# Re-tiling of the token MLP's hidden dimension into full 128-row blocks with a split remainder, and unrolling of the tensor engine's attention-round loop

A Trainium2 kernel in raw Bass, reviewed for correctness before it was run.

## The reference

~~~python
import numpy as np
import jax
import jax.numpy as jnp
def _softmax(x, axis=-1):
    return jax.nn.softmax(x, axis=axis)
def _gelu(x):
    return jax.nn.gelu(x, approximate=True)
def _silu(x):
    return jax.nn.silu(x)
def _sigmoid(x):
    return jax.nn.sigmoid(x)
def _layernorm(x, axis=-1, eps=1e-05):
    m = jnp.mean(x, axis=axis, keepdims=True)
    v = jnp.var(x, axis=axis, keepdims=True)
    return (x - m) / jnp.sqrt(v + eps)
def _scatter_add(tgt, idx, src, axis=0):
    return tgt.at[idx].add(src)
def _segment_sum(src, seg, n):
    return jax.ops.segment_sum(src, seg, n)
kernel_name = 'mk_audio_tower_d1_tok_audfeat512_r4_236433'
def setup_inputs(seed: int=0):
    np.random.seed(seed)
    _w = jnp.asarray
    def _rec_inputs():
        import jax
        import jax.numpy as jnp
        _rk = jax.random.key(seed)
        x = -0.0003702 + 0.999946 * jax.random.normal(jax.random.fold_in(_rk, 1), (16, 64, 750), jnp.float32)
        return x
    x = _rec_inputs()
    def _L0_tok_setup():
        import jax, jax.numpy as jnp
        import numpy as np
        PATCH_SIZE = 200
        EMBED_DIM = 128
        IN_FEATURES = 2 * (PATCH_SIZE // 2 + 1)
        HIDDEN = 4 * IN_FEATURES
        key = jax.random.key(seed)
        k_x, k_w1, k_b1, k_w2, k_b2 = jax.random.split(key, 5)
        scale1 = 1.0 / np.sqrt(IN_FEATURES)
        scale2 = 1.0 / np.sqrt(HIDDEN)
        return {'x': jax.random.normal(k_x, (64, 64, 1000), dtype=jnp.float32), 'w1': jax.random.normal(k_w1, (IN_FEATURES, HIDDEN), dtype=jnp.float32) * scale1, 'b1': jax.random.normal(k_b1, (HIDDEN,), dtype=jnp.float32) * scale1, 'w2': jax.random.normal(k_w2, (HIDDEN, EMBED_DIM), dtype=jnp.float32) * scale2, 'b2': jax.random.normal(k_b2, (EMBED_DIM,), dtype=jnp.float32) * scale2}
    _L0_tok_all = _L0_tok_setup()
    _L0_tok_in = {k: v for k, v in _L0_tok_all.items() if k in ('w1', 'b1', 'w2', 'b2')}
    del _L0_tok_all
    def _L0_attn_setup():
        import jax, jax.numpy as jnp
        import numpy as np
        HEADS = 8
        DIM_HEAD = 64
        SCALE = DIM_HEAD ** (-0.5)
        DIM = 128
        INNER = HEADS * DIM_HEAD
        def sparsemax(z):
            n = z.shape[-1]
            z_sorted = jnp.flip(jnp.sort(z, axis=-1), axis=-1)
            cssv = jnp.cumsum(z_sorted, axis=-1)
            r = jnp.arange(1, n + 1, dtype=z.dtype)
            support = 1.0 + r * z_sorted > cssv
            k = jnp.sum(support, axis=-1, keepdims=True)
            tau = (jnp.take_along_axis(cssv, k - 1, axis=-1) - 1.0) / k.astype(z.dtype)
            return jnp.maximum(z - tau, 0.0)
        key = jax.random.key(seed)
        k1, k2, k3, k4 = jax.random.split(key, 4)
        B, N = (2, 512)
        x = jax.random.normal(k1, (B, N, DIM), dtype=jnp.float32)
        W_qkv = jax.random.normal(k2, (DIM, 3 * INNER), dtype=jnp.float32) * DIM ** (-0.5)
        W_out = jax.random.normal(k3, (INNER, DIM), dtype=jnp.float32) * INNER ** (-0.5)
        b_out = jax.random.normal(k4, (DIM,), dtype=jnp.float32) * 0.02
        return {'x': x, 'W_qkv': W_qkv, 'W_out': W_out, 'b_out': b_out}
    _L0_attn_all = _L0_attn_setup()
    _L0_attn_in = {k: v for k, v in _L0_attn_all.items() if k in ('W_qkv', 'W_out', 'b_out')}
    del _L0_attn_all
    def _L0_ffn_setup():
        import jax, jax.numpy as jnp
        import numpy as np
        B, T, D = (4, 2048, 128)
        E, F, CAP = (8, 512, 1024)
        key = jax.random.key(seed)
        ks = jax.random.split(key, 6)
        s = 0.02
        return {'x': jax.random.normal(ks[0], (B, T, D), dtype=jnp.float32), 'Wr': jax.random.normal(ks[1], (D, E), dtype=jnp.float32) * s, 'W1': jax.random.normal(ks[2], (E, D, F), dtype=jnp.float32) * s, 'b1': jax.random.normal(ks[3], (E, F), dtype=jnp.float32) * s, 'W2': jax.random.normal(ks[4], (E, F, D), dtype=jnp.float32) * s, 'b2': jax.random.normal(ks[5], (E, D), dtype=jnp.float32) * s}
    _L0_ffn_all = _L0_ffn_setup()
    _L0_ffn_in = {k: v for k, v in _L0_ffn_all.items() if k in ('Wr', 'W1', 'b1', 'W2', 'b2')}
    del _L0_ffn_all
    return {'x': x, 'L0_tok_w1': _L0_tok_in['w1'], 'L0_tok_b1': _L0_tok_in['b1'], 'L0_tok_w2': _L0_tok_in['w2'], 'L0_tok_b2': _L0_tok_in['b2'], 'L0_attn_W_qkv': _L0_attn_in['W_qkv'], 'L0_attn_W_out': _L0_attn_in['W_out'], 'L0_attn_b_out': _L0_attn_in['b_out'], 'L0_ffn_Wr': _L0_ffn_in['Wr'], 'L0_ffn_W1': _L0_ffn_in['W1'], 'L0_ffn_b1': _L0_ffn_in['b1'], 'L0_ffn_W2': _L0_ffn_in['W2'], 'L0_ffn_b2': _L0_ffn_in['b2']}
def reference(x, L0_tok_w1, L0_tok_b1, L0_tok_w2, L0_tok_b2, L0_attn_W_qkv, L0_attn_W_out, L0_attn_b_out, L0_ffn_Wr, L0_ffn_W1, L0_ffn_b1, L0_ffn_W2, L0_ffn_b2):
    import jax
    import jax.numpy as jnp
    def _L0_tok_ref(x, w1, b1, w2, b2):
        import jax, jax.numpy as jnp
        import numpy as np
        PATCH_SIZE = 200
        EMBED_DIM = 128
        IN_FEATURES = 2 * (PATCH_SIZE // 2 + 1)
        HIDDEN = 4 * IN_FEATURES
        B, C, T = x.shape
        P = PATCH_SIZE
        pad = -T % P
        if pad:
            x = jnp.pad(x, ((0, 0), (0, 0), (0, pad)))
            T = T + pad
        S = T // P
        xp = x.reshape(B, C, S, P)
        fr = jnp.fft.rfft(xp, axis=-1)
        feats = jnp.concatenate([jnp.abs(fr), jnp.angle(fr)], axis=-1)
        h = jax.nn.gelu(feats @ w1 + b1, approximate=False)
        out = h @ w2 + b2
        return out.reshape(B, C * S, EMBED_DIM)
    def _L0_attn_ref(x, W_qkv, W_out, b_out):
        import jax, jax.numpy as jnp
        import numpy as np
        HEADS = 8
        DIM_HEAD = 64
        SCALE = DIM_HEAD ** (-0.5)
        DIM = 128
        INNER = HEADS * DIM_HEAD
        def sparsemax(z):
            n = z.shape[-1]
            z_sorted = jnp.flip(jnp.sort(z, axis=-1), axis=-1)
            cssv = jnp.cumsum(z_sorted, axis=-1)
            r = jnp.arange(1, n + 1, dtype=z.dtype)
            support = 1.0 + r * z_sorted > cssv
            k = jnp.sum(support, axis=-1, keepdims=True)
            tau = (jnp.take_along_axis(cssv, k - 1, axis=-1) - 1.0) / k.astype(z.dtype)
            return jnp.maximum(z - tau, 0.0)
        B, N, _ = x.shape
        qkv = x @ W_qkv
        q, k, v = jnp.split(qkv, 3, axis=-1)
        def to_heads(t):
            return t.reshape(B, N, HEADS, DIM_HEAD).transpose(0, 2, 1, 3)
        q, k, v = (to_heads(q), to_heads(k), to_heads(v))
        sim = jnp.einsum('bhid,bhjd->bhij', q, k) * SCALE
        attn = sparsemax(sim)
        out = jnp.einsum('bhij,bhjd->bhid', attn, v)
        out = out.transpose(0, 2, 1, 3).reshape(B, N, INNER)
        return out @ W_out + b_out
    def _L0_ffn_ref(x, Wr, W1, b1, W2, b2):
        import jax, jax.numpy as jnp
        import numpy as np
        B, T, D = (4, 2048, 128)
        E, F, CAP = (8, 512, 1024)
        Bb, Tt, Dd = x.shape
        N = Bb * Tt
        C = min(CAP, N)
        x_flat = x.reshape(N, Dd)
        logits = x_flat @ Wr
        probs = jax.nn.softmax(logits, axis=0)
        vals, idx = jax.lax.top_k(probs.T, C)
        selected = x_flat[idx]
        h = jax.nn.gelu(jnp.einsum('ecd,edf->ecf', selected, W1) + b1[:, None, :], approximate=False)
        out_e = jnp.einsum('ecf,efd->ecd', h, W2) + b2[:, None, :]
        weighted = vals[..., None] * out_e
        output = jnp.zeros_like(x_flat).at[idx.reshape(-1)].add(weighted.reshape(-1, Dd))
        return output.reshape(Bb, Tt, Dd)
    h = _L0_tok_ref(x, L0_tok_w1, L0_tok_b1, L0_tok_w2, L0_tok_b2)
    h = h + _L0_attn_ref(_layernorm(h, axis=-1), L0_attn_W_qkv, L0_attn_W_out, L0_attn_b_out)
    h = h + _L0_ffn_ref(_layernorm(h, axis=-1), L0_ffn_Wr, L0_ffn_W1, L0_ffn_b1, L0_ffn_W2, L0_ffn_b2)
    return h
_drawn_inputs = setup_inputs
def setup_inputs(seed=0):
    import zlib
    import numpy as np
    out = dict(_drawn_inputs(seed))
    spreads = {}
    factors = {'L0_tok_b1': 6.599,
     'L0_tok_b2': 8.0,
     'L0_attn_b_out': 8.0,
     'L0_ffn_Wr': 64.0,
     'L0_ffn_W1': 64.0,
     'L0_ffn_b1': 64.0,
     'L0_ffn_W2': 64.0,
     'L0_ffn_b2': 64.0}
    for name, (base, spread) in spreads.items():
        noise = np.random.default_rng([zlib.crc32(name.encode()), seed]).standard_normal(out[name].shape)
        drawn = base * np.exp(spread * noise) if base else spread * noise
        out[name] = jnp.asarray(drawn.astype(out[name].dtype))
    for name, factor in factors.items():
        out[name] = (out[name] * factor).astype(out[name].dtype)
    return out
~~~

## The kernel before

This version passed the check below.

Parts that the change does not touch are left out, as marked.

~~~python
import math
from contextlib import ExitStack
import numpy as np
import concourse.bass as bass
from concourse import mybir
ds = bass.ds
class Tally:
    def __init__(self, sem):
        self.sem, self.base, self.k = sem, 0, 0
    def up(self, n=1):
        self.k += n
        return self.base + self.k
    def now(self):
        return self.base + self.k
    def enter(self, i, start, per):
        self.start, self.per, self.outer = start, per, self.base + self.k
        self.base, self.k = self.outer + (i - start) * per, 0
    def leave(self, trips):
        assert self.k == self.per, (self.k, self.per)
        self.base, self.k = self.outer + trips * self.per, 0
class Counts:
    def __init__(self, sems):
# ... lines 23 to 25 left out
    def job(self, s):
        return s, self.t[f"slot{s}"].up()
    def enter(self, i, start, per):
        self.loop = per
        for n, k in per.items():
            self.t[n].enter(i, start, k)
    def leave(self, trips):
        for n in self.loop:
            self.t[n].leave(trips)
PLAN = [("score", 4), ("turn", 0), ("out", 1), ("turn", 1), ("relu", 2), ("score", 5), ("mix", 0),
# ... lines 36 to 41 left out
NO_JOB = ("mix", "relu", "relu next", "magnitudes", "half phases")
BEFORE = ("hid", "emb", "col1", "qk", "v", "next", "relu next")
AFTER = (("out", 1), ("col2", 0), ("logit", 0))
START = [("first", 0), ("first", 3), ("first", 2), ("first", 1), ("magnitudes", 3), ("emb", 0), ("col1", 0),
         ("qk", 0), ("qk", 1), ("qk", 2), ("qk", 3), ("next", 0), ("next", 2), ("next", 1), ("hid", 0),
         ("v", 1), ("half phases", 2), ("half phases", 3), ("v", 0), ("next", 3), ("relu next", 0),
         ("hid", 1), ("relu next", 1), ("hid", 2), ("hid", 3), ("emb", 1)]
END = [("out", 1), ("col2", 0), ("logit", 0)]
STEPS = [("residual", 1), ("second norm", 0), ("largest", 2), ("thresholds", 2), ("largest", 3), ("settle", 2),
# ... lines 51 to 53 left out
STEPS_BEFORE = tuple((s, d) for s in ("largest", "thresholds", "settle") for d in (0, 1))
STEPS_AFTER = (("residual", 1), "second norm")
def steps(skip=()):
    return [(step, n) for step, n in STEPS
            if not (skip and (AFTER[0] in skip and (step in STEPS_AFTER or (step, n) in STEPS_AFTER)
                              or "next" in skip and (step, n) in STEPS_BEFORE
                              or "emb" in skip and step in ("embeddings", "first norm")))]
def walk(c, plan, skip=()):
    at = 0
    for kind, n in plan:
        job = None
        if kind not in NO_JOB:
            if kind not in skip and (kind, n) not in skip:
                job = c.job(at % 3)
            at += 1
        elif kind == "mix" and n % 4 == 0:
            c.heads = c.job(3)
        if kind not in skip and (kind, n) not in skip:
            yield kind, n, job
def per_round(rounds):
    n = {f"slot{s}": 0 for s in range(4)}
    at = 0
    for kind, k in PLAN:
        if kind not in NO_JOB:
            n[f"slot{at % 3}"] += rounds
            at += 1
        elif kind == "mix" and k % 4 == 0:
            n["slot3"] += rounds
    return n
def audio_tower(nc, x, tok_w1, tok_b1, tok_w2, tok_b2, w_qkv, w_out, b_out, w_r, e_w1, e_b1, e_w2, e_b2,
                cos_c, sin_c, out):
    f32, bf16, i32 = mybir.dt.float32, mybir.dt.bfloat16, mybir.dt.int32
    ALU, ACT, AX = mybir.AluOpType, mybir.ActivationFunctionType, mybir.AxisListType
    RMAX, RADD = bass.bass_isa.ReduceOp.max, bass.bass_isa.ReduceOp.add
    P = 128
    B, CH, T = x.shape
    PATCH = 200
    S = -(-T // PATCH)
    BINS = PATCH // 2 + 1
    HALF = PATCH // 2
    HID = tok_w1.shape[1]
    D = tok_w2.shape[1]
    MT = 7
    MW = -(-HID // MT)
    MS = [min(MW, HID - MW * m) for m in range(MT)]
    ROWS = B * CH
    PARTS = ROWS * S // 1024
    NTOK = ROWS * S
    NT = NTOK // P
    G = NTOK // 512
    SEQ = NTOK // B
    HEADS, DH = 8, 64
    INNER = HEADS * DH
    E = w_r.shape[1]
    F = e_w1.shape[2]
    CAP = min(1024, NTOK)
    CT = CAP // P
    EPS = 1e-5
    TINY = 1e-36
    SIGN, PI_BITS = -2147483648, 0x40490FDB
    LOWEST = -3.0e38
    rows2 = nc.dram_tensor("rows2", (NTOK, D), f32, kind="Internal").ap()
    ctx = ExitStack()
    with ctx:
        def sb(name, shape, dt=f32):
            return ctx.enter_context(nc.sbuf_tensor(name, shape, dt))
        def carve(name, words):
            area = sb(name, [P, words])
            def stage(start=0):
                at = [start]
# ... lines 124 to 144 left out
        even_t = cut([BINS, 1024])
        odd_t = cut([HALF - 1, 1024])
        re_sq = cut([BINS, 1024])
        im_sq = cut([BINS, 1024])
        cosb = cut([BINS, BINS])
        sinb = cut([HALF - 1, BINS])
        cut = front(16384)
        re = [cut([BINS, 1024]) for i in range(2)]
        im = [cut([BINS, 1024]) for i in range(2)]
        pi_im = cut([BINS, 1024])
        mag_sq = cut([BINS, 1024])
        den = cut([BINS, 1024])
        cut = back()
        f_mag = cut([BINS, NTOK])
        f_ang = cut([BINS, NTOK])
        f_cor = cut([BINS, NTOK])
        w1m = sb("w1m", [BINS, HID])
        w1a = sb("w1a", [BINS, HID])
        b1c = sb("b1c", [MW, MT])
        w2t = sb("w2t", [MW, MT, D])
        b2b = sb("b2b", [P, D])
        bob = sb("bob", [P, D])
        wqkv = sb("wqkv", [P, 3 * INNER])
        wo = sb("wo", [P, INNER // P, D])
        wr = sb("wr", [P, E])
        h = sb("h", [P, NT, D])
        hid = sb("hid", [MW, MT, 512])
        stats = sb("stats", [P, 4, 6])
        mv = sb("mv", [P, 4, 2])
        var_eps = sb("var_eps", [P, 4])
        rstd = sb("rstd", [P, 4])
        zero = sb("zero", [P, 1])
        minus_half = sb("minus_half", [P, 4])
        xn = sb("xn", [P, 4, D])
        xn2 = sb("xn2", [P, 4, D])
        cut = front()
        qk = [cut([P, 8, 512]) for i in range(2)]
        v_sb = [cut([P, 4, INNER]) for i in range(2)]
        NS = 8
        sc = [cut([P, 4, SEQ]) for i in range(NS)]
        prob = [cut([P, 4, SEQ]) for i in range(2)]
        o_t = cut([P, 4, SEQ])
        cut = back()
        cut([P, 2 * NTOK])
        sc2 = cut([P, 8, SEQ])
# ... lines 190 to 215 left out
        JB = 8
        BITS = 30
# ... lines 218 to 259 left out
        ps = [ctx.enter_context(nc.psum_tensor(f"ps{i}", [P, 1024], f32)) for i in range(4)]
        names = ["slot0", "slot1", "slot2", "slot3",
                 "full0", "full1", "full2", "full3",
                 "free0", "free1", "free2", "free3",
                 "held", "pool_held",
                 "x_in", "zero_ok", "basis_in", "tok_w_in", "att_w_in", "const", "fold", "fold_used",
                 "re_ok", "im_ok", "sq_ok", "msq_ok",
                 "mag_ok", "den_ok", "ratio_ok", "atan_ok", "feat_ok", "ve_ok", "rstd_ok", "xn_ok",
# ... lines 268 to 271 left out
        sems = {n: None if n.startswith("slot") and n[4:].isdigit() else ctx.enter_context(nc.semaphore(n))
# ... lines 273 to 282 left out
            v.tensor_scalar(var_eps[:, :], mv[:, :, 1], EPS, None, ALU.add).then_inc(sems["ve_ok"], 1)
            v.wait_ge(sems["rstd_ok"], c.up("rstd_ok"))
            for j in range(4):
                last = v.tensor_scalar(to[:, j, :], tiles[:, j, :], mv[:, j, 0:1], rstd[:, j:j + 1],
                                       ALU.subtract, ALU.mult)
            return last
        @block.sync
        def _(sp):
            c = Counts(sems)
            for n in ("free0", "free1", "free2", "free3", "fold_used", "rows_out"):
                sp.sem_inc(sems[n], 1)
            xr = x.rearrange("b c t -> (b c) t")
            with sp.Fori(0, NTOK // 1024) as i:
                sp.wait_ge(sems["fold_used"], i + 1)
                sp.dma_start(x_cur[:, :, 0:T], xr[ds(i * (2 * P), 2 * P), :].rearrange("(t p) n -> p t n", p=P))\
                    .then_inc(sems["x_in"], 16)
            sp.dma_start(w1m[:, :], tok_w1[0:BINS, :]).then_inc(sems["tok_w_in"], 16)
            sp.dma_start(w1a[:, :], tok_w1[BINS:2 * BINS, :]).then_inc(sems["tok_w_in"], 16)
            for m in range(MT):
                sp.dma_start(w2t[0:MS[m], m, :], tok_w2[m * MW:m * MW + MS[m], :]).then_inc(sems["tok_w_in"], 16)
                sp.dma_start(b1c[0:MS[m], m:m + 1], tok_b1[m * MW:m * MW + MS[m]].rearrange("(p a) -> p a", a=1))\
                    .then_inc(sems["tok_w_in"], 16)
            sp.dma_start(b2b[:, :], tok_b2.partition_broadcast(P)).then_inc(sems["tok_w_in"], 16)
            sp.dma_start(bob[:, :], b_out.partition_broadcast(P)).then_inc(sems["tok_w_in"], 16)
            sp.dma_start(wqkv[:, :], w_qkv).then_inc(sems["att_w_in"], 16)
            sp.dma_start(wo[:, :, :], w_out.rearrange("(k p) d -> p k d", p=P)).then_inc(sems["att_w_in"], 16)
            sp.dma_start(wr[:, :], w_r).then_inc(sems["att_w_in"], 16)
            with sp.Fori(0, G) as t:
                c.enter(t, 0, {"xn2_ok": 1})
                sp.wait_ge(sems["xn2_ok"], c.up("xn2_ok"))
                sp.dma_start(rows2[ds(t * 512, 512), :].rearrange("(j p) d -> p j d", p=P),
                             xn2[:, :, :]).then_inc(sems["rows_out"], 16)
                c.leave(G)
            sp.dma_start(out.rearrange("b s d -> (b s) d").rearrange("(j p) d -> p j d", p=P),
                         h[:, :, :]).then_inc(sems["rows_out"], 16)
            with sp.Fori(0, E // 2) as n:
                for p in range(2):
                    e = n * 2
                    sp.wait_ge(sems["ew_used"], e + (p + 1))
                    sp.dma_start(ew1[p][:, :], e_w1[ds(e + p, 1), :, :].rearrange("e d f -> (e d) f"))\
                        .then_inc(sems[f"ew_in{p}"], 16)
                    sp.dma_start(ew2[p][:, :, :], e_w2[ds(e + p, 1), :, :].rearrange("e (k f) d -> f (e k) d", f=P))\
                        .then_inc(sems[f"ew_in{p}"], 16)
                    sp.dma_start(eb1[p][:, :], e_b1[ds(e + p, 1), :].rearrange("e (k f) -> f (e k)", f=P),
                                 allow_slow_non_contiguous=True).then_inc(sems[f"ew_in{p}"], 16)
                    sp.dma_start(eb2[p][:, :], e_b2[ds(e + p, 1), :].partition_broadcast(P))\
                        .then_inc(sems[f"ew_in{p}"], 16)
            sp.wait_ge(sems["y_out"], 16 * E * CT)
        @block.gpsimd
        def _(g):
# ... lines 333 to 337 left out
            g.memset(seg16[:, :, :], 1.0)
            g.iota(iota_r[:, :], [[1, P]], base=0, channel_multiplier=0, allow_small_or_imprecise_dtypes=True)
            g.iota(iota_p[:, :], [[0, 1]], base=0, channel_multiplier=1, allow_small_or_imprecise_dtypes=True)
            g.drain()
            g.affine_select(out=ident[:, :], in_=ident[:, :], compare_op=ALU.not_equal, fill=1.0,
# ... lines 343 to 399 left out
            def gather(e, p):
# ... lines 401 to 403 left out
                for s in range(CT):
                    g.indirect_dma_start(xg[p][:, s, :], None, rows2[:, :],
                                         bass.IndirectOffsetOnAxis(ap=gather_at[p][:, s:s + 1], axis=0))\
                        .then_inc(sems[f"xg_in{p}"], 16)
            def scatter(e, p, first=False):
                g.wait_ge(sems["y_ok"], e + 1)
                if not first:
# ... lines 411 to 430 left out
        def _(a):
# ... lines 432 to 436 left out
            def empty(job, dst, cols, func=ACT.Copy, **kw):
                filled(job)
                s = job[0]
                a.activation(dst, ps[s][:, 0:cols], func, **kw).then_inc(sems[f"free{s}"], 1)
            def columns(i):
                for s, (k, dst) in enumerate(((BINS, even_t), (HALF - 1, odd_t))):
                    filled(c.job(s))
                    for t in range(2):
                        last = a.activation(
                            dst[:, t * 512:(t + 1) * 512].rearrange("k (r s) -> k s r", s=S),
                            ps[s][0:k, t * 512:(t + 1) * 512].rearrange("k (s r) -> k s r", s=S), ACT.Copy)
                    last.then_inc(sems[f"free{s}"], 1)
            def real_imaginary(i):
                if i > 1:
                    a.wait_ge(sems["ratio_ok"], i - 1)
                filled(c.job(2))
                a.activation(re[i % 2][:, :], ps[2][0:BINS, :], ACT.Copy)
                a.drain().then_inc(sems["re_ok"], 1)
                filled(c.job(3))
                a.activation(im[i % 2][:, :], ps[3][0:BINS, :], ACT.Identity, bias=zero[0:BINS, :])
                a.drain().then_inc(sems["im_ok"], 1)
                a.activation(re_sq[:, :], ps[2][0:BINS, :], ACT.Square).then_inc(sems["free2"], 1)
                a.activation(im_sq[:, :], ps[3][0:BINS, :], ACT.Square).then_inc(sems["free3"], 1)
                a.drain().then_inc(sems["sq_ok"], 1)
            def magnitudes(i):
                a.wait_ge(sems["msq_ok"], i + 1)
                a.activation(f_mag[:, i * 1024:(i + 1) * 1024], mag_sq[:, :], ACT.Sqrt).then_inc(sems["mag_ok"], 1)
            def half_phases(i):
                a.wait_ge(sems["ratio_ok"], i + 1)
                for t in (2 * i, 2 * i + 1):
                    a.activation(f_ang[:, t * 512:(t + 1) * 512], f_ang[:, t * 512:(t + 1) * 512], ACT.Arctan)\
                        .then_inc(sems["atan_ok"], 1)
            a.wait_ge(sems["zero_ok"], 1)
            columns(0)
            real_imaginary(0)
            for i in range(PARTS - 1):
                columns(i + 1)
                magnitudes(i)
                real_imaginary(i + 1)
                if i:
                    half_phases(i - 1)
            a.wait_ge(sems["tok_w_in"], 16 * (4 + 2 * MT))
            def attention_round(t, p, plan=PLAN, skip=()):
                for kind, n, job in walk(c, plan, skip):
                    if kind in ("first", "hid"):
                        filled(job)
                        for m in range(2 * n, min(2 * n + 2, MT)):
                            last = a.activation(hid[0:MS[m], m, :], ps[job[0]][0:MS[m], m % 2 * 512:(m % 2 + 1) * 512],
                                                ACT.Gelu, bias=b1c[0:MS[m], m:m + 1])
                        last.then_inc(sems[f"free{job[0]}"], 1)
                    elif kind == "emb":
                        empty(job, emb[:, :], 512)
                    elif kind == "out":
                        empty(job, att[n][:, :], 2 * D)
                    elif kind == "logit":
                        filled(job)
                        a.activation(lg[:, :, ds((t - 1) * 4, 4)].rearrange("p e j -> p j e"),
                                     ps[job[0]][:, 0:4 * E].rearrange("p (j e) -> p j e", e=E), ACT.Copy)\
                            .then_inc(sems[f"free{job[0]}"], 1)
                    elif kind == "magnitudes":
                        magnitudes(n)
                    elif kind == "half phases":
                        half_phases(n)
                    elif kind == "col1":
                        empty(job, xcur[:, :], 512)
                    elif kind == "col2":
                        empty(job, x2_t[:, :], 512)
                    elif kind == "qk":
                        empty(job, qk[1 - p][:, 2 * n:2 * n + 2, :].rearrange("p a n -> p (a n)"), 1024,
                              scale=DH ** -0.5 if n < 2 else 1.0)
                    elif kind == "v":
                        empty(job, v_sb[1 - p][:, 2 * n:2 * n + 2, :].rearrange("p a n -> p (a n)"), 1024)
                    elif kind in ("score", "next"):
                        empty(job, sc[n][:, :, :].rearrange("p a n -> p (a n)"), 1024)
                    elif kind in ("relu", "relu next"):
                        a.wait_ge(sems["tau_ok"], (t + 1 if kind == "relu next" else t) * 4 + (n // 2 + 1))
                        for r in range(4):
                            a.activation(prob[n % 2][:, r, :], sc[n][:, r, :], ACT.Relu,
                                         bias=minus_tau[:, n // 2, n % 2 * 4 + r:n % 2 * 4 + r + 1])
                        a.drain().then_inc(sems["relu_ok"], 1)
                    elif kind == "turn":
                        empty(job, prob_t[n % 2][:, :, :].rearrange("p a n -> p (a n)"), 1024)
                    elif kind == "mix" and n % 4 == 3:
                        empty(c.heads, o_t[:, :, :].rearrange("p a n -> p (a n)"), 1024)
            attention_round(-1, 1, START)
            attention_round(0, 0, skip=AFTER)
            with a.Fori(0, G // 2 - 2) as r:
                c.enter(r, 0, per_round(2))
                attention_round(r * 2 + 1, 1)
                attention_round(r * 2 + 2, 0)
                c.leave(G // 2 - 2)
            attention_round(G - 3, 1)
            attention_round(G - 2, 0, skip=("hid", "emb"))
            attention_round(G - 1, 1, skip=BEFORE)
            attention_round(G, 0, END)
            a.wait_ge(sems["ex_in"], 1)
            a.activation(pr[:, :, :], lg[:, :, :], ACT.Exp).then_inc(sems["ex_ok"], 1)
            for n, (part, ok) in enumerate(((pr, "pr_ok"), (rest, "rest_ok"))):
                a.wait_ge(sems[ok], 1)
                a.activation(half16[:, :, :], part[:, :, :], ACT.Copy)
# ... lines 537 to 548 left out
            with a.Fori(0, E // 2 - 1) as n:
# ... lines 550 to 553 left out
                c.up("slot3", 4)
                c.leave(E // 2 - 1)
            expert_gelus(E // 2 - 1, 0)
            expert_columns()
            expert_gelus(E // 2 - 1, 1)
        @block.tensor
        def _(t_):
            c = Counts(sems)
            mm = nc.tensor.matmul
            def slot(job):
                c.hidden.pop(job[0], None)
                t_.wait_ge(sems[f"free{job[0]}"], job[1])
                return ps[job[0]]
            def emptied(job):
                t_.wait_ge(sems[f"free{job[0]}"], job[1] + 1)
            def done(job, ins):
                ins.then_inc(sems[f"full{job[0]}"], 1)
            c.hidden = {}
            t_.sem_inc(sems["xg_used"], 2)
            t_.wait_ge(sems["const"], 1)
            with t_.Fori(0, NTOK // 1024) as i:
                c.enter(i, 0, {"fold": 2} | {f"slot{s}": 1 for s in range(4)})
                jobs = [c.job(s) for s in range(4)]
                for s, (src, k) in enumerate(((even, BINS), (odd, HALF - 1))):
                    t_.wait_ge(sems["fold"], c.up("fold"))
                    o = slot(jobs[s])
                    for q in range(2 * S):
                        last = nc.tensor.transpose(o[0:k, q * P:(q + 1) * P], src[:, q, :], ident[:, :])
                    done(jobs[s], last)
                t_.wait_ge(sems["basis_in"], 32)
                for s, basis, cols in ((2, cosb, even_t), (3, sinb, odd_t)):
                    emptied(jobs[s - 2])
                    o = slot(jobs[s])
                    for q in range(2):
                        last = mm(o[0:BINS, q * 512:(q + 1) * 512], basis[:, :], cols[:, q * 512:(q + 1) * 512],
                                  start=True, stop=True)
                    done(jobs[s], last)
                c.leave(NTOK // 1024)
            def attention_round(t, p, plan=PLAN, skip=()):
                qkv, turned, heads = [], {}, {1: (3, c.t["slot3"].now())}
                for kind, n, job in walk(c, plan, skip):
                    if kind in ("first", "hid"):
                        g = t + 1 if kind == "first" else t + 2
                        if n == 0:
                            t_.wait_ge(sems["feat_ok"], g + 1)
                        o = slot(job)
                        c.hidden[job[0]] = job
                        for m in range(2 * n, min(2 * n + 2, MT)):
                            for w, f in ((w1m, f_mag), (w1a, f_ang)):
                                last = mm(o[0:MS[m], m % 2 * 512:(m % 2 + 1) * 512], w[:, m * MW:m * MW + MS[m]],
                                          f[:, ds(g * 512, 512)], start=(w is w1m), stop=(w is w1a))
                        done(job, last)
                    elif kind == "emb":
                        o = slot(job)
                        for gelu in c.hidden.values():
                            emptied(gelu)
                        c.hidden = {}
                        for j in range(4):
                            for m in range(MT):
                                last = mm(o[:, j * D:(j + 1) * D], hid[0:MS[m], m, j * P:(j + 1) * P],
                                          w2t[0:MS[m], m, :], start=(m == 0), stop=(m == MT - 1))
                        done(job, last)
                    elif kind in ("col1", "col2"):
                        src, ok, g = (xn, "xn_ok", t + 2) if kind == "col1" else (xn2, "xn2_ok", t)
                        t_.wait_ge(sems[ok], g)
                        o = slot(job)
                        for j in range(4):
                            last = nc.tensor.transpose(o[:, j * P:(j + 1) * P], src[:, j, :], ident[:, :])
                        done(job, last)
                        if kind == "col1":
                            columns = job
                        else:
                            columns2 = job
                    elif kind == "qk":
                        if n == 0:
                            emptied(columns)
                        o = slot(job)
                        for q in range(2):
                            m = 2 * n + q
                            last = mm(o[:, q * 512:(q + 1) * 512], wqkv[:, m * P:(m + 1) * P], xcur[:, :],
                                      start=True, stop=True)
                        done(job, last)
                        qkv.append(job)
                    elif kind == "v":
                        o = slot(job)
                        for q in range(2):
                            last = mm(o[:, q * 512:(q + 1) * 512], xcur[:, (2 * n + q) * P:(2 * n + q + 1) * P],
                                      wqkv[:, 2 * INNER:3 * INNER], start=True, stop=True)
                        done(job, last)
                        qkv.append(job)
                    elif kind in ("score", "next"):
                        b, hp = divmod(n, 4)
                        z = qk[1 - p if kind == "next" else p]
                        o = slot(job)
                        if kind == "next" and n == 0:
                            for g in {g[0]: g for g in qkv if g[0] != job[0]}.values():
                                emptied(g)
                        for it in range(2):
                            for a_ in range(2):
                                r = slice(a_ * DH, (a_ + 1) * DH)
                                last = mm(o[:, a_ * 512 + it * SEQ:a_ * 512 + (it + 1) * SEQ],
                                          z[r, hp, b * SEQ + it * P:b * SEQ + (it + 1) * P],
                                          z[r, 4 + hp, b * SEQ:(b + 1) * SEQ], start=True, stop=True)
                        done(job, last)
                    elif kind == "turn":
                        t_.wait_ge(sems["relu_ok"], t * 8 + (n + 1))
                        o = slot(job)
                        for a_ in range(2):
# ... lines 662 to 668 left out
                    elif kind == "mix":
# ... lines 670 to 674 left out
                        emptied(turned[n])
                        o = ps[3]
                        for jb in range(2):
                            for a_ in range(2):
                                hd = 2 * hp + a_
                                last = mm(o[a_ * DH:(a_ + 1) * DH, hp * SEQ:(hp + 1) * SEQ],
                                          v_sb[p][:, 2 * b + jb, hd * DH:(hd + 1) * DH],
                                          prob_t[n % 2][:, 2 * a_ + jb, :], start=(jb == 0), stop=(jb == 1))
                        if hp == 3:
                            done(c.heads, last)
                    elif kind == "out":
                        emptied(heads[n])
                        o = slot(job)
                        for it in range(2):
                            for k in range(4):
                                last = mm(o[:, it * D:(it + 1) * D], o_t[:, k, it * P:(it + 1) * P], wo[:, k, :],
                                          start=(k == 0), stop=(k == 3))
                        done(job, last)
                    elif kind == "logit":
                        emptied(columns2)
                        o = slot(job)
                        for j in range(4):
                            last = mm(o[:, j * E:(j + 1) * E], x2_t[:, j * P:(j + 1) * P], wr[:, :],
                                      start=True, stop=True)
                        done(job, last)
            t_.wait_ge(sems["tok_w_in"], 16 * (4 + 2 * MT))
            t_.wait_ge(sems["att_w_in"], 48)
            attention_round(-1, 1, START)
            attention_round(0, 0, skip=AFTER)
            with t_.Fori(0, G // 2 - 2) as r:
                c.enter(r, 0, per_round(2))
                attention_round(r * 2 + 1, 1)
                attention_round(r * 2 + 2, 0)
                c.leave(G // 2 - 2)
            attention_round(G - 3, 1)
            attention_round(G - 2, 0, skip=("hid", "emb"))
            attention_round(G - 1, 1, skip=BEFORE)
            attention_round(G, 0, END)
            def total(n, mask, rows):
                t_.wait_ge(sems["cnt_in"], n + 1)
                job = c.job(0)
                o = slot(job)[:, 0:rows * JB].rearrange("p (r j) -> p r j", j=JB)
                for j in range(0, NT, JB):
                    last = mm(o, ones[:, :], mask[:, :, j:j + JB], start=(j == 0), stop=(j + JB == NT))
                done(job, last)
            with t_.Fori(0, BITS // 10) as n:
                c.enter(n, 0, {"slot0": 5})
                for k in range(5):
                    total(n * 5 + k, met, 3 * E)
                c.leave(BITS // 10)
            total(BITS // 2, gt, E)
            for n, m in enumerate((eq, sel)):
                t_.wait_ge(sems["rk_in"], n + 1)
                job = c.job(0)
                o = slot(job)
                mm(o[:, 0:E * NT], not_before[:, :], m[:, :, :].rearrange("p e j -> p (e j)"), start=True, stop=True)
                done(job, mm(o[:, 512:512 + E * NT], ones[:, :], m[:, :, :].rearrange("p e j -> p (e j)"),
                             start=True, stop=True))
            def expert_slots(e):
                t_.wait_ge(sems["hot_ok"], e + 1)
                job = c.job(3)
                o = slot(job)
                for j in range(NT):
                    last = mm(o[:, 0:5 * CT], lo_hot[:, j, :], hi_val[:, j, :, :].rearrange("p v s -> p (v s)"),
                              start=(j == 0), stop=(j == NT - 1))
                done(job, last)
            def expert_columns(n, p):
                t_.wait_ge(sems[f"xg_in{p}"], (n + 1) * (16 * CT))
                job = c.job(2)
                o = slot(job)
# ... lines 745 to 748 left out
            def expert_hidden(n, p):
                t_.wait_ge(sems[f"ew_in{p}"], (n + 1) * 64)
                emptied((2, c.t["slot2"].now()))
                t_.sem_inc(sems["xg_used"], 1)
                jobs = []
                for m in range(F // P):
                    jobs.append(c.job(m % 2))
                    o = slot(jobs[-1])
                    for q in range(CAP // 512):
                        last = mm(o[:, q * 512:(q + 1) * 512], ew1[p][:, m * P:(m + 1) * P],
                                  xg_t[:, q * 512:(q + 1) * 512], start=True, stop=True)
                    done(jobs[-1], last)
# ... lines 761 to 787 left out
        def _(v):
# ... lines 789 to 814 left out
            def features(groups):
                for t in groups:
                    v.wait_ge(sems["atan_ok"], t + 1)
                    fa = f_ang[:, t * 512:(t + 1) * 512]
                    v.scalar_tensor_tensor(fa, fa, 2.0, f_cor[:, t * 512:(t + 1) * 512], ALU.mult, ALU.add)\
                        .then_inc(sems["feat_ok"], 1)
            def phases(i):
# ... lines 822 to 828 left out
                v.tensor_scalar(pi_im[:, :].bitcast(i32), m[:, :].bitcast(i32), SIGN, PI_BITS,
                                ALU.bitwise_and, ALU.bitwise_or)
                v.drain()
                v.wait_ge(sems["re_ok"], i + 1)
                v.scalar_tensor_tensor(f_cor[:, part], r[:, :], 0.0, pi_im[:, :], ALU.is_lt, ALU.mult)
                v.wait_ge(sems["sq_ok"], i + 1)
                v.scalar_tensor_tensor(mag_sq[:, :], re_sq[:, :], TINY, im_sq[:, :], ALU.add, ALU.add)\
                    .then_inc(sems["msq_ok"], 1)
                if i + 2 < PARTS:
                    fold(i + 2)
                v.wait_ge(sems["mag_ok"], i + 1)
                if i:
                    v.wait_ge(sems["ratio_ok"], i)
                v.scalar_tensor_tensor(den[:, :].bitcast(i32), r[:, :].bitcast(i32), SIGN,
                                       f_mag[:, part].bitcast(i32), ALU.bitwise_and, ALU.bitwise_or)
                v.drain()
                v.tensor_tensor(den[:, :], den[:, :], r[:, :], ALU.add)
                if i + 1 == PARTS:
                    v.wait_ge(sems["tok_w_in"], 16 * (4 + 2 * MT))
                    c.start = {(k, n): job for k, n, job in walk(c, START)}
                    embeddings(c.start["emb", 0], 0)
                    first_norm(0)
                v.drain()
                v.reciprocal(den[:, :], den[:, :]).then_inc(sems["den_ok"], 1)
            def largest(d, jobs):
                for u in range(2):
                    emptied(jobs[u])
                v.sem_inc(sems["held"], 1)
                v.drain()
                for r in range(8):
                    v.max(top[:, r, 0:8], sc[2 * d + r // 4][:, r % 4, :])
            ahead = []
            def thresholds(d):
                v.drain()
                for r in range(8):
                    v.match_replace(sc2[:, r, :], top[:, r, 0:8], sc[2 * d + r // 4][:, r % 4, :], LOWEST)
                v.drain()
# ... lines 866 to 918 left out
            def settle(d, more_follow):
# ... lines 920 to 934 left out
                v.tensor_scalar(minus_tau[:, d, :], tau[:, d, :], -1.0, None, ALU.mult).then_inc(sems["tau_ok"], 1)
            def attention_round(t, skip=(), last=False):
                jobs = {(k, n): job for k, n, job in walk(c, PLAN, skip)}
                mine = steps(skip)
# ... lines 939 to 972 left out
            def second_norm(t):
                v.wait_ge(sems["rows_out"], t * 16 + 1)
                v.sem_inc(sems["held"], 1)
                layernorm(v, c, h[:, ds(t * 4, 4), :], xn2).then_inc(sems["xn2_ok"], 1)
            fold(0)
            fold(1)
# ... lines 979 to 1059 left out
            def ranks(mask):
# ... lines 1061 to 1063 left out
                v.drain()
                v.tensor_tensor(flat(rank), flat(rank), ps[0][:, 0:E * NT], ALU.add).then_inc(sems["free0"], 1)
                v.drain()
            ranks(eq)
# ... lines 1068 to 1080 left out
            def one_hots(e):
# ... lines 1082 to 1095 left out
                v.drain().then_inc(sems["hot_ok"], 1)
            def slots(n, p, first=False):
                e = n * 2 + p
                job = c.job(3)
# ... lines 1100 to 1143 left out
_INS = ['x', 'L0_tok_w1', 'L0_tok_b1', 'L0_tok_w2', 'L0_tok_b2', 'L0_attn_W_qkv', 'L0_attn_W_out', 'L0_attn_b_out',
        'L0_ffn_Wr', 'L0_ffn_W1', 'L0_ffn_b1', 'L0_ffn_W2', 'L0_ffn_b2']
_OUT = ((16, 256, 128), 'float32')
# ... lines 1147 to 1153 left out
def build(nc, shapes):
    args = [nc.dram_tensor(f"in_{n}_dram", shape, dt, kind="ExternalInput").ap() for n, shape, dt in shapes]
    cosines, sines = spectrum_bases()
    cos_c = nc.dram_tensor("cosines", cosines.shape, mybir.dt.float32, kind="ExternalInput").ap()
    sin_c = nc.dram_tensor("sines", sines.shape, mybir.dt.float32, kind="ExternalInput").ap()
    out = nc.dram_tensor("out_0_dram", _OUT[0], mybir.dt.float32, kind="ExternalOutput").ap()
# ... lines 1160 to 1176 left out
~~~

## The change

The hidden width of 808 is cut into six full 128-row blocks plus a 40-row remainder, instead of seven blocks of up to 116 rows. The remainder is computed for both 256-token halves of a group side by side, one half on partitions 0 to 39 and the other on 64 to 103, so each half uses its own part of the PE array. The second projection runs the full blocks first and then adds the remainder from the two row halves in alternation. The tensor engine's two-trip loop over attention rounds becomes a Python loop, so its addresses and waits are constants.

~~~diff
--- before.py
+++ after.py
@@ -92,18 +92,19 @@
     BINS = PATCH // 2 + 1
     HALF = PATCH // 2
     HID = tok_w1.shape[1]
     D = tok_w2.shape[1]
-    MT = 7
-    MW = -(-HID // MT)
-    MS = [min(MW, HID - MW * m) for m in range(MT)]
+    MT = HID // P
+    MR = HID - MT * P
+    DH = 64
+    HALVES = ((0, MR), (DH, DH + MR))
     ROWS = B * CH
     PARTS = ROWS * S // 1024
     NTOK = ROWS * S
     NT = NTOK // P
     G = NTOK // 512
     SEQ = NTOK // B
-    HEADS, DH = 8, 64
+    HEADS = 8
     INNER = HEADS * DH
     E = w_r.shape[1]
     F = e_w1.shape[2]
     CAP = min(1024, NTOK)
@@ -159,17 +160,18 @@
         f_ang = cut([BINS, NTOK])
         f_cor = cut([BINS, NTOK])
         w1m = sb("w1m", [BINS, HID])
         w1a = sb("w1a", [BINS, HID])
-        b1c = sb("b1c", [MW, MT])
-        w2t = sb("w2t", [MW, MT, D])
+        b1c = sb("b1c", [P, MT + 1])
+        w2t = sb("w2t", [P, MT + 1, D])
         b2b = sb("b2b", [P, D])
         bob = sb("bob", [P, D])
         wqkv = sb("wqkv", [P, 3 * INNER])
         wo = sb("wo", [P, INNER // P, D])
         wr = sb("wr", [P, E])
         h = sb("h", [P, NT, D])
-        hid = sb("hid", [MW, MT, 512])
+        hid = sb("hid", [P, MT, 512])
+        hid_r = sb("hid_r", [P, 256])
         stats = sb("stats", [P, 4, 6])
         mv = sb("mv", [P, 4, 2])
         var_eps = sb("var_eps", [P, 4])
         rstd = sb("rstd", [P, 4])
@@ -297,11 +299,15 @@
                 sp.dma_start(x_cur[:, :, 0:T], xr[ds(i * (2 * P), 2 * P), :].rearrange("(t p) n -> p t n", p=P))\
                     .then_inc(sems["x_in"], 16)
             sp.dma_start(w1m[:, :], tok_w1[0:BINS, :]).then_inc(sems["tok_w_in"], 16)
             sp.dma_start(w1a[:, :], tok_w1[BINS:2 * BINS, :]).then_inc(sems["tok_w_in"], 16)
-            for m in range(MT):
-                sp.dma_start(w2t[0:MS[m], m, :], tok_w2[m * MW:m * MW + MS[m], :]).then_inc(sems["tok_w_in"], 16)
-                sp.dma_start(b1c[0:MS[m], m:m + 1], tok_b1[m * MW:m * MW + MS[m]].rearrange("(p a) -> p a", a=1))\
+            sp.dma_start(w2t[:, 0:MT, :], tok_w2[0:MT * P, :].rearrange("(m p) d -> p m d", p=P))\
+                .then_inc(sems["tok_w_in"], 16)
+            sp.dma_start(b1c[:, 0:MT], tok_b1[0:MT * P].rearrange("(m p) -> p m", p=P),
+                         allow_slow_non_contiguous=True).then_inc(sems["tok_w_in"], 16)
+            for r0, r1 in HALVES:
+                sp.dma_start(w2t[r0:r1, MT, :], tok_w2[MT * P:HID, :]).then_inc(sems["tok_w_in"], 16)
+                sp.dma_start(b1c[r0:r1, MT:MT + 1], tok_b1[MT * P:HID].rearrange("(p a) -> p a", a=1))\
                     .then_inc(sems["tok_w_in"], 16)
             sp.dma_start(b2b[:, :], tok_b2.partition_broadcast(P)).then_inc(sems["tok_w_in"], 16)
             sp.dma_start(bob[:, :], b_out.partition_broadcast(P)).then_inc(sems["tok_w_in"], 16)
             sp.dma_start(wqkv[:, :], w_qkv).then_inc(sems["att_w_in"], 16)
@@ -474,16 +480,20 @@
                 magnitudes(i)
                 real_imaginary(i + 1)
                 if i:
                     half_phases(i - 1)
-            a.wait_ge(sems["tok_w_in"], 16 * (4 + 2 * MT))
+            a.wait_ge(sems["tok_w_in"], 16 * 10)
             def attention_round(t, p, plan=PLAN, skip=()):
                 for kind, n, job in walk(c, plan, skip):
                     if kind in ("first", "hid"):
                         filled(job)
                         for m in range(2 * n, min(2 * n + 2, MT)):
-                            last = a.activation(hid[0:MS[m], m, :], ps[job[0]][0:MS[m], m % 2 * 512:(m % 2 + 1) * 512],
-                                                ACT.Gelu, bias=b1c[0:MS[m], m:m + 1])
+                            last = a.activation(hid[:, m, :], ps[job[0]][:, m % 2 * 512:(m % 2 + 1) * 512],
+                                                ACT.Gelu, bias=b1c[:, m:m + 1])
+                        if 2 * n == MT:
+                            for r0, r1 in HALVES:
+                                last = a.activation(hid_r[r0:r1, :], ps[job[0]][r0:r1, 0:256],
+                                                    ACT.Gelu, bias=b1c[r0:r1, MT:MT + 1])
                         last.then_inc(sems[f"free{job[0]}"], 1)
                     elif kind == "emb":
                         empty(job, emb[:, :], 512)
                     elif kind == "out":
@@ -599,20 +609,29 @@
                         o = slot(job)
                         c.hidden[job[0]] = job
                         for m in range(2 * n, min(2 * n + 2, MT)):
                             for w, f in ((w1m, f_mag), (w1a, f_ang)):
-                                last = mm(o[0:MS[m], m % 2 * 512:(m % 2 + 1) * 512], w[:, m * MW:m * MW + MS[m]],
+                                last = mm(o[:, m % 2 * 512:(m % 2 + 1) * 512], w[:, m * P:(m + 1) * P],
                                           f[:, ds(g * 512, 512)], start=(w is w1m), stop=(w is w1a))
+                        if 2 * n == MT:
+                            for w, f in ((w1m, f_mag), (w1a, f_ang)):
+                                for t2, (r0, r1) in enumerate(HALVES):
+                                    last = mm(o[r0:r1, 0:256], w[:, MT * P:HID], f[:, ds(g * 512 + t2 * 256, 256)],
+                                              start=(w is w1m), stop=(w is w1a))
                         done(job, last)
                     elif kind == "emb":
                         o = slot(job)
                         for gelu in c.hidden.values():
                             emptied(gelu)
                         c.hidden = {}
                         for j in range(4):
                             for m in range(MT):
-                                last = mm(o[:, j * D:(j + 1) * D], hid[0:MS[m], m, j * P:(j + 1) * P],
-                                          w2t[0:MS[m], m, :], start=(m == 0), stop=(m == MT - 1))
+                                mm(o[:, j * D:(j + 1) * D], hid[:, m, j * P:(j + 1) * P], w2t[:, m, :],
+                                   start=(j == 0 and m == 0), stop=False)
+                        for j in (0, 2, 1, 3):
+                            r0, r1 = HALVES[j // 2]
+                            last = mm(o[:, j * D:(j + 1) * D], hid_r[r0:r1, j % 2 * P:(j % 2 + 1) * P],
+                                      w2t[r0:r1, MT, :], start=False, stop=(j == 3))
                         done(job, last)
                     elif kind in ("col1", "col2"):
                         src, ok, g = (xn, "xn_ok", t + 2) if kind == "col1" else (xn2, "xn2_ok", t)
                         t_.wait_ge(sems[ok], g)
@@ -696,17 +715,15 @@
                         for j in range(4):
                             last = mm(o[:, j * E:(j + 1) * E], x2_t[:, j * P:(j + 1) * P], wr[:, :],
                                       start=True, stop=True)
                         done(job, last)
-            t_.wait_ge(sems["tok_w_in"], 16 * (4 + 2 * MT))
+            t_.wait_ge(sems["tok_w_in"], 16 * 10)
             t_.wait_ge(sems["att_w_in"], 48)
             attention_round(-1, 1, START)
             attention_round(0, 0, skip=AFTER)
-            with t_.Fori(0, G // 2 - 2) as r:
-                c.enter(r, 0, per_round(2))
+            for r in range(G // 2 - 2):
                 attention_round(r * 2 + 1, 1)
                 attention_round(r * 2 + 2, 0)
-                c.leave(G // 2 - 2)
             attention_round(G - 3, 1)
             attention_round(G - 2, 0, skip=("hid", "emb"))
             attention_round(G - 1, 1, skip=BEFORE)
             attention_round(G, 0, END)
@@ -843,9 +860,9 @@
                                        f_mag[:, part].bitcast(i32), ALU.bitwise_and, ALU.bitwise_or)
                 v.drain()
                 v.tensor_tensor(den[:, :], den[:, :], r[:, :], ALU.add)
                 if i + 1 == PARTS:
-                    v.wait_ge(sems["tok_w_in"], 16 * (4 + 2 * MT))
+                    v.wait_ge(sems["tok_w_in"], 16 * 10)
                     c.start = {(k, n): job for k, n, job in walk(c, START)}
                     embeddings(c.start["emb", 0], 0)
                     first_norm(0)
                 v.drain()
~~~

## The check

The check is the build for the chip, then a run in the instruction-level simulator with its race detector on. The run must end, and the outputs must be finite and agree with the reference within bounds. The ways it can end:

A. it passes
B. a data race: two accesses to the same memory (SBUF, PSUM or DRAM) that nothing orders, a PSUM bank conflict among them
C. a semaphore race: a wait that different increments can meet, or an increment or clear that is not ordered with a wait and can change what the wait sees
D. deadlock or hang: instructions wait on each other for ever, whether the build finds the cycle, the simulator stops, or the run times out
E. NaN or inf turns up in an output or on the way
F. wrong values: finite, but they differ from the reference by more than the check allows
G. a read of memory that was never written or still holds another tile's data, or an access out of bounds
H. the build refuses the kernel: no space, an operand or instruction that the hardware rules do not allow, or a check of the builder such as low-precision accumulation
I. the chip stops the program with an error

## The review, before the run

**Sizes.** HID = 808, so MT = 6, MR = 40 and HALVES = ((0, 40), (64, 104)). NTOK = 4096 and G = 8, so the unrolled loop has two trips.

**Weight loads.** The increments on `tok_w_in` come from w1m and w1a (2), the bulk w2t and b1c loads (2), two halves of two loads each (4), and b2b and bob (2). That makes ten, and all three visible waits say `16 * 10`. The strided b1c load carries `allow_slow_non_contiguous=True`, as the eb1 load already does.

**SBUF.** Per partition, hid falls from 14336 to 12288 bytes and hid_r adds 1024, so space shrinks. Rows 40–63 and 104–127 of `w2t[:, MT, :]` and `hid_r` are never written and never read.

**Job mapping.** n = 0..2 cover m = 0..5. n = 3 has an empty m range and takes `if 2 * n == MT` on both PE and ACT. `last` is always set, and there is one increment per job as before.

**hid_r reuse.** ACT writes it under the n = 3 job. The emb step waits for every outstanding gelu, in `slot(job)` for its own slot and through `c.hidden` for the others. In START, the next gelu follows ACT's emptying of emb, which waits on PE's `done`. The order is the same as for hid.

**Hidden remainder in PSUM.** The outputs `o[r0:r1, 0:256]` start at partitions 0 and 64. With M = 40 they touch quadrants 0–1 and 2–3, so the second `start` does not clear the first half's bits. These are column tiles on different partitions of one bank, and the "mix" step already interleaves groups in this way.

**Indices.** Half t2 holds tokens t2*256 onward. In emb, j uses `HALVES[j // 2]` and columns `j % 2 * P`, which picks the right tokens. Both partition ranges hold a copy of the last 40 rows of w2.

**Accumulation flags in emb.** All four j blocks share one 2 KiB bank. Only j = 0, m = 0 has start. It clears the bank's bits on all four quadrants, so j = 1..3 overwrite on first touch and later matmuls add. A start per j would have lost partial sums, and this version avoids that.

**Unrolled loop.** `Tally.k` grows by the same per-round counts that `enter` and `leave` supplied, so later bases agree with the engines that still loop. Waits such as `t * 8 + (n + 1)` simply become integers.

**Least trusted place.** The emb tail:

`for j in (0, 2, 1, 3): r0, r1 = HALVES[j // 2]`

Its operands are `hid_r[r0:r1, ...]` and `w2t[r0:r1, MT, :]`. With K = 40 the matmuls sit in row tile 0 for j = 0 and 1, and in row tile 64 for j = 2 and 3. The chosen order alternates row tiles, so neighbours can run together.

Every output is `o[:, j*D:(j+1)*D]`, columns 0 to 511 of the slot, on all 128 partitions. That is one bank in all four quadrants. The Trainium skill's page "PSUM — Partial Sum Buffer" says different row tiles may not access one PSUM bank at the same time, that software must keep them apart, and that at four or more fp32 columns the collision error is raised. Disjoint columns do not help, and each write here is 128 columns.

No wait stands between j = 0 and j = 2, between 2 and 1, or between 1 and 3. Program order on PE is not a separation for row tiles that are meant to overlap.

The existing score step also alternates row tiles, but it writes `a_ * 512 + it * SEQ`, so each row tile has its own bank. Emb lacks that separation although the slot's second bank is unused. The old emb used only K = 116 and 112 at row 0, so it could not meet this conflict.

What remains open is whether the race detector models overlap between row tiles of one engine. If it treats PE as strictly serial, the values are right and the run passes.

A 0.38, B 0.50, C 0.01, D 0.02, E 0.01, F 0.03, G 0.01, H 0.03, I 0.01

Forecast: B

## The result

The version failed with a data race.

~~~text
PsumBankConflict: PSUM bank conflict (core 0): PE WRITE(ps1) and the earlier PE WRITE(ps1) both use PSUM bank 2, partitions 0-31, and nothing orders them: the earlier instruction is PE instruction #121 and engine PE is only synchronized with PE instructions through #96. PSUM collision: two Tensor Engine matmuls from different row tiles (stationary operands at SBUF partitions 0 and 64, tiling mode 64x128) write the same PSUM bank quadrant (partitions 0-127 and 0-127) without ordering. The PE array runs different row tiles of one tiling mode concurrently; on trn2 this is NRT error 1004 (PSUM_COLLISION) at 4 or more fp32 columns per matmul and silently wrong sums at 1-2 columns. Order the two with a semaphore wait, or put them on different banks. (neuron-cc's scheduler fences such pairs, in a pass concourse does not run; Tile serializes the accesses to each PSUM bank.)
Prior Instruction I-1835 :  PE Matmult out=[dt.float32@ps1_set:[[1024, 128], [1, 128]]] in=[dt.float32@w2t_set+768:[[896, 40], [1, 128]], dt.float32@hid_r_set:[[256, 40], [1, 128]]] start_tensor_calc=False stop_tensor_calc=False tile_size=(64, 128) tile_position=(0, 0) 
Current Instruction I-1836 :  PE Matmult out=[dt.float32@ps1_set+256:[[1024, 128], [1, 128]]] in=[dt.float32@w2t_set+58112:[[896, 40], [1, 128]], dt.float32@hid_r_set+16384:[[256, 40], [1, 128]]] start_tensor_calc=False stop_tensor_calc=False tile_size=(64, 128) tile_position=(64, 0) 
~~~

## The repair

A later version passed the same check. Against the failing version:

~~~diff
--- before.py
+++ after.py
@@ -489,19 +489,22 @@
                         for m in range(2 * n, min(2 * n + 2, MT)):
                             last = a.activation(hid[:, m, :], ps[job[0]][:, m % 2 * 512:(m % 2 + 1) * 512],
                                                 ACT.Gelu, bias=b1c[:, m:m + 1])
                         if 2 * n == MT:
                             for r0, r1 in HALVES:
                                 last = a.activation(hid_r[r0:r1, :], ps[job[0]][r0:r1, 0:256],
                                                     ACT.Gelu, bias=b1c[r0:r1, MT:MT + 1])
                         last.then_inc(sems[f"free{job[0]}"], 1)
                     elif kind == "emb":
-                        empty(job, emb[:, :], 512)
+                        filled(job)
+                        a.activation(emb[:, :].rearrange("p (b n) -> p b n", b=2),
+                                     ps[job[0]][:, :].rearrange("p (b n) -> p b n", b=2)[:, :, 0:2 * D], ACT.Copy)\
+                            .then_inc(sems[f"free{job[0]}"], 1)
                     elif kind == "out":
                         empty(job, att[n][:, :], 2 * D)
                     elif kind == "logit":
                         filled(job)
                         a.activation(lg[:, :, ds((t - 1) * 4, 4)].rearrange("p e j -> p j e"),
                                      ps[job[0]][:, 0:4 * E].rearrange("p (j e) -> p j e", e=E), ACT.Copy)\
                             .then_inc(sems[f"free{job[0]}"], 1)
                     elif kind == "magnitudes":
                         magnitudes(n)
@@ -618,25 +621,27 @@
                                     last = mm(o[r0:r1, 0:256], w[:, MT * P:HID], f[:, ds(g * 512 + t2 * 256, 256)],
                                               start=(w is w1m), stop=(w is w1a))
                         done(job, last)
                     elif kind == "emb":
                         o = slot(job)
                         for gelu in c.hidden.values():
                             emptied(gelu)
                         c.hidden = {}
                         for j in range(4):
+                            at = j // 2 * 512 + j % 2 * D
                             for m in range(MT):
-                                mm(o[:, j * D:(j + 1) * D], hid[:, m, j * P:(j + 1) * P], w2t[:, m, :],
-                                   start=(j == 0 and m == 0), stop=False)
+                                mm(o[:, at:at + D], hid[:, m, j * P:(j + 1) * P], w2t[:, m, :],
+                                   start=(j % 2 == 0 and m == 0), stop=False)
                         for j in (0, 2, 1, 3):
+                            at = j // 2 * 512 + j % 2 * D
                             r0, r1 = HALVES[j // 2]
-                            last = mm(o[:, j * D:(j + 1) * D], hid_r[r0:r1, j % 2 * P:(j % 2 + 1) * P],
-                                      w2t[r0:r1, MT, :], start=False, stop=(j == 3))
+                            last = mm(o[:, at:at + D], hid_r[r0:r1, j % 2 * P:(j % 2 + 1) * P],
+                                      w2t[r0:r1, MT, :], start=False, stop=(j % 2 == 1))
                         done(job, last)
                     elif kind in ("col1", "col2"):
                         src, ok, g = (xn, "xn_ok", t + 2) if kind == "col1" else (xn2, "xn2_ok", t)
                         t_.wait_ge(sems[ok], g)
                         o = slot(job)
                         for j in range(4):
                             last = nc.tensor.transpose(o[:, j * P:(j + 1) * P], src[:, j, :], ident[:, :])
                         done(job, last)
                         if kind == "col1":
~~~

## Which parts matter

Each of these was run through the same check:

- only the part of the repair at lines 498 to 498 (from `empty(job, emb[:, :], 512)`) of the failing version: failed with a data race, as before
- only the part of the repair at lines 627 to 633 (from `for m in range(MT):`) of the failing version: read memory that it had not written, or went out of bounds ("RuntimeError: Attempt to read data for psum tensor ps1 (id: 2) accessed memory that's partially uninitialized")

## Why

**The fault.** The embedding tail walks `for j in (0, 2, 1, 3):` with `r0, r1 = HALVES[j // 2]`. Its operands are `hid_r[r0:r1, ...]` and `w2t[r0:r1, MT, :]`, so j = 0 and 1 read SBUF partitions 0–39, and j = 2 and 3 read partitions 64–103. These are two row tiles of the PE array. All four write `o[:, j * D:(j + 1) * D]`, which is columns 0 to 511 on all 128 partitions, or one PSUM bank.

Nothing waits between the four matmuls. Different row tiles of one tiling mode run concurrently, so issue order does not keep their writes apart. Disjoint columns do not help, because the conflict is per bank and quadrant.

**The message, counted out.** The first PE loop has four trips. Each trip has 16 transposes and 4 matmuls, which makes 80 in all. The four "first" jobs of START have 4 matmuls each, giving 96.

Emb then waits for their outstanding gelus, in `slot(job)` for its own slot and with `emptied(gelu)` for the others, which agrees with "only synchronized with PE instructions through #96". The full blocks are 4 × 6 = 24 matmuls, #97 to #120, so #121 is the tail at j = 0.

The printed operands agree:
- I-1835 reads `w2t_set+768` (6 × 128, partition 0) and writes column 0.
- I-1836 reads `w2t_set+58112`, which is 64 × 896 + 768, and `hid_r_set+16384`, which is 64 × 256. It writes column 256. That is j = 2.

This emb is the fifth slotted job of START, at index 4, and 4 % 3 gives slot 1. That matches `ps1`, whose first bank is bank 2.

**The repair.** On PE, `at = j // 2 * 512 + j % 2 * D` puts j = 0 and 1 in the slot's first bank and j = 2 and 3 in its second. Each row tile then writes a bank of its own, as the score step already does with `a_ * 512`. This cures the fault: the concurrency remains, but the two tiles no longer share a bank.

`start=(j % 2 == 0 and m == 0)` follows from the move, because the second bank needs its own clear of written bits. The runs do not test that flag apart from the address. The `stop` edit follows the new grouping, and by the skill's PSUM page the flag has no observable effect on hardware.

The ACT copy now takes 256 columns from each bank and still delivers j = 0..3 in order to `emb`.

**What the part runs decide.** The ACT part alone fails with the same race, so it does not remove it. The PE part alone gets past the race and then fails with a read of partially uninitialized `ps1`. The old `empty(job, emb[:, :], 512)` reads columns 256–511, which emb no longer writes. The earlier visible full-width writes to ps1, the odd transposes, cover only rows 0 to 98. The PE part therefore removes the race, and the ACT part is needed to follow the new layout.

**Not involved.** The repair leaves the weight loads, the column-tiled hidden remainder, the `16 * 10` waits and the unrolled loop as they were, and the repaired version passed with them.

**Not settled.** Changing only the tail order to 0, 1, 2, 3 was not run. It would still put j = 1 and j = 2 on different row tiles of one bank with no wait. A semaphore wait between tiles, which the message offers, was not run either.

## On a chip

It would do harm on a chip. The Trainium skill's page "PSUM — Partial Sum Buffer" reports that two TensorE writes from different row tiles of one tiling mode into one bank and quadrant raise error 1004 at four or more fp32 columns per matmul, and each write here has 128. The tool message says the same for trn2; no chip run of this kernel is shown.

## The review in hindsight

The review forecast B and named the cause. The deciding step was to compare two things for each tail matmul: the SBUF partitions of its operands, "row tile 0 for j = 0 and 1, and in row tile 64 for j = 2 and 3", and its output bank, "one bank in all four quadrants". It then refused to count program order as separation, and found no wait between j = 0 and j = 2, the exact pair the tool reported.

It contrasted emb with the score step, where `a_ * 512` gives each row tile its own bank, and noted that the slot's second bank was unused. The repair uses that bank.

The 0.38 left on A rested on whether the detector models overlap inside one engine. The result settles that it does.

## What to carry to other kernels

When a change splits a contraction into pieces that start at different SBUF partitions, list for each matmul its row tile and its output bank and quadrants. Two row tiles of one tiling mode may not write the same bank and quadrant without a wait or an explicit drain between them; disjoint columns and PE program order are not enough. If the outputs move to another bank, give that bank its own first `start`, and move the reader's columns in the same edit, or it will read columns that the new layout does not write.
